# A change to a kernel

A Trainium2 kernel in Tile. Each change is traced through the code before it is run; then its result is given, and at the end why.

## The inputs

From the reference program:

~~~python
kernel_name = 'mk_conv_attn_hybrid_d2_conv_nchw256_f14e14'
~~~

The reference program's inputs, by name, type and shape:

~~~text
x: float32 [1, 256, 64, 64]
L0_conv_Wq: float32 [256, 256]
L0_conv_Wk: float32 [256, 256]
L0_conv_Wv: float32 [256, 256]
L0_conv_Wout: float32 [256, 768]
L0_conv_bout: float32 [256]
L1_attn_w_qkv: float32 [256, 768]
L1_attn_b_qkv: float32 [768]
L1_attn_w_out: float32 [256, 256]
L1_attn_b_out: float32 [256]
L1_ffn_Wr: float32 [256, 8]
L1_ffn_br: float32 [8]
L1_ffn_ln_g: float32 [8, 256]
L1_ffn_ln_b: float32 [8, 256]
L1_ffn_W1: float32 [8, 256, 1024]
L1_ffn_b1: float32 [8, 1024]
L1_ffn_W2: float32 [8, 1024, 256]
L1_ffn_b2: float32 [8, 256]
~~~

## The kernel

This version passes the check below. Parts that the changes do not touch are left out, as marked.

~~~python
from contextlib import ExitStack, nullcontext
import numpy as np
import concourse.bass as bass
import concourse.tile as tile
from concourse import mybir
from concourse._compat import with_exitstack
F32 = mybir.dt.float32
BF16 = mybir.dt.bfloat16
I32 = mybir.dt.int32
AF = mybir.ActivationFunctionType
ALU = mybir.AluOpType
AX = mybir.AxisListType
PSUM = bass.MemoryType.PSUM
P = 128
C = 256
KC = C // P
N = 4096
NT = N // P
CH = 512
NCH = N // CH
IMG = 64
SW = 8
BH = 16
NB = IMG // BH
CELL = SW * SW
D = 32
GRP = 8
REACH = (4, 2, 1)
NW = len(REACH)
# ... lines 30 to 38 stand in the diff
_MCELL0 = [sum(_MCELLS[:i]) for i in range(NW)]
_PARTS = {
# ... lines 41 to 47 stand in the diff
    for _name, _width in _part.items():
        _AT[_name] = slice(_W, _W + _width)
        _W += _width
def constants():
    out = np.zeros((P, _W), np.float32)
    p = np.arange(P)
    out[:, _AT["ident"]] = np.eye(P)
    out[:, _AT["group"]] = (p[:, None] // GRP == p[None, :] // GRP) / GRP
    out[:, _AT["head"]] = p[:, None] // D == np.arange(4)[None, :]
    a, b, c = p[:, None] % SW, p[:, None] // SW, np.arange(SW)[None, :]
    out[:, _AT["xmask"]] = np.concatenate([a >= 0 * c, a >= c, a < c], 1)
    rel = [np.arange(-SW * r, SW * r + BH)[None, :] for r in REACH]
# ... lines 60 to 63 left out
    col = np.arange(D)[None, :]
    out[:, _AT["sums"]] = np.concatenate([col == 4 * n + p[:, None] // D for n in ns], 1)
    y, c = np.divmod(np.arange(CH)[None, :], SW)
    out[:, _AT["before8"]] = (b < y) & (a < c)
    c, y = np.arange(SW)[None, :], np.arange(IMG + 1)[None, :]
    out[:, _AT["sides"]] = np.concatenate(
        [np.concatenate([(a < c) & (b >= 0), BH * m + b < y], 1) for m in range(NB)], 1
    )
    out[:, _AT["rank"]] = NE - np.arange(NE)
    out[:, _AT["iota"]] = np.arange(P)
    out[:, _AT["before"]] = p[:, None] < p[None, :]
# ... lines 75 to 82 stand in the diff
def tile_conv_attn_hybrid(ctx: ExitStack, tc: tile.TileContext, a: dict, out: bass.AP):
    nc = tc.nc
    const = ctx.enter_context(tc.tile_pool(name="const", bufs=1))
    keep = ctx.enter_context(tc.tile_pool(name="keep", bufs=1))
    def psum(name, bufs):
        return tc.tile_pool(name=name, bufs=bufs, space=PSUM)
    def constants_of(part, pool):
        names = list(_PARTS[part])
        first, last = _AT[names[0]].start, _AT[names[-1]].stop
        got = pool.tile([P, last - first], F32, name=f"cst{part}")
        nc.sync.dma_start(got, a["constants"][:, first:last])
        return {x: got[:, _AT[x].start - first : _AT[x].stop - first] for x in names}
    cst = constants_of("", const)
    ident = cst["ident"]
    t = keep.tile([P, NT, C + NE], F32, name="t")
    wr_sum = keep.tile([P, NE], F32, name="wr_sum")
    act = keep.tile([P, KC, N], F32, name="act")
    class Norm:
        def __init__(self, pool, name):
            self.pool = pool
            self.mv = pool.tile([P, NT, 2], F32, name=f"{name}_mv")
            self.rstd = pool.tile([P, NT], F32, name=f"{name}_rstd")
# ... lines 105 to 109 left out
        def begin(self, first, last):
            nc.vector.tensor_scalar_add(self.rstd[:, first:last], self.var[:, first:last], 1e-5)
            nc.scalar.sqrt(self.rstd[:, first:last], self.rstd[:, first:last])
        def end(self, first, last):
            nc.vector.reciprocal(self.rstd[:, first:last], self.rstd[:, first:last])
# ... lines 115 to 125 left out
    less = keep.tile([P, NB], F32, name="less")
    early = act[:, :, 3 * N // 4 : 3 * N // 4 + 3 * C + NE]
    rows6 = keep.tile([6, P], F32, name="bias_rows")
    def first_mean(i):
        mean = norm1.mean[:, i : i + 1]
# ... lines 131 to 133 left out
        var = norm1.var[:, i : i + 1]
# ... lines 135 to 146 left out
    ahead = [lambda: None] + [lambda i=i: first_mean(i) for i in range(NB)]
# ... lines 148 to 155 left out
    def tok(i):
        return slice(P * i, P * (i + 1))
# ... lines 158 to 160 left out
        got = pool.tile([P, n], F32, name=f"{name}_all")
        nc.scalar.dma_start(got, a[name].partition_broadcast(P))
        return got
    def rstd_of(pool, var, n, eps):
        r = pool.tile([P, n], F32, tag="rstd", name="rstd")
        nc.vector.tensor_scalar_add(r, var, eps)
        nc.scalar.sqrt(r, r)
        nc.vector.reciprocal(r, r)
        return r
# ... lines 170 to 181 left out
    def banks(ps):
        return (
            lambda tag="mm": ps.tile([P, CH], F32, tag=tag, name=f"ps_{tag}"),
            lambda: ps.tile([P, 2, CH], F32, tag="two", name="ps_two"),
        )
    with ExitStack() as phase:
        wts = phase.enter_context(tc.tile_pool(name="c_wts", bufs=1))
# ... lines 189 to 192 left out
        big = phase.enter_context(tc.tile_pool(name="c_big", bufs=1))
        dram = phase.enter_context(tc.tile_pool(name="c_dram", bufs=1, space=bass.MemoryType.DRAM))
        def weights(g):
            gs = slice(P * g, P * (g + 1))
            w3 = big.tile([P, KC, 3, P], F32, tag="w3", name="w3")
            for n, name in enumerate(("wqT", "wkT", "wvT")):
                nc.sync.dma_start(w3[:, :, n, :], a[name][:, gs].rearrange("(k p) o -> p k o", p=P))
            return w3
# ... lines 201 to 206 left out
        with (
            tc.tile_pool(name="c_x", bufs=1) as small,
# ... lines 209 to 224 left out
            x = big.tile([P, KC, N], F32, tag="qk", name="x")
# ... lines 226 to 237 left out
            root = wts.tile([P, 1], F32, name="root")
# ... lines 239 to 247 left out
            mean = small.tile([P, KC], F32, name="mean")
            nc.vector.tensor_copy(mean, mean_ps[:, :KC])
            off = small.tile([P, KC], F32, name="off")
# ... lines 251 to 266 left out
        rows = big.tile([P, NB, C // D, 4 * IMG], F32, tag="qk", name="rows")
# ... lines 268 to 422 left out
            qk = big.tile([P, 2, N], F32, tag="qk", name="qk")
# ... lines 424 to 485 left out
        def finish():
            while chores:
                chores.pop(0)()
# ... lines 489 to 492 left out
        turns, latest, owed = [0], [None], [0]
# ... lines 494 to 531 left out
            bank = lambda: ps.tile([P, CH], F32, tag="acc", name="ps_acc", bufs=2)
            score = lambda: ps.tile([P, CH], F32, tag="sc", name="ps_sc", bufs=6)
# ... lines 534 to 544 left out
                    by = work.tile([P, CH], F32, name="by", bufs=4)
# ... lines 546 to 695 left out
        for g in range(KC):
            with tc.tile_pool(name="c_prep", bufs=1) as prep, psum("c_ps1", 2) as ps:
                of = prepare(g, w3, prep, ps)
            if g + 1 < KC:
                w3 = weights(g + 1)
            if g == KC - 1:
                with tc.issue_after(sigmoid[0]):
                    nc.scalar.sqrt(root, ident[:, :1])
                early_weights(early)
                nc.sync.dma_start(rows6[:4], a["L1_attn_b_qkv"][: 2 * C].rearrange("(m p) -> m p", p=P))
                nc.sync.dma_start(rows6[4:], a["L1_attn_b_out"].rearrange("(m p) -> m p", p=P))
            with tc.tile_pool(name="c_work", bufs=1) as work, psum("c_ps2", 1) as ps:
                attend(g, work, ps, *of)
    def to_channels(src, dst, ps):
        tp = ps.tile([P, CH], F32, tag="mm", name="ps_mm")
        for k in range(KC):
            last = nc.tensor.transpose(tp[:, tok(k)], src[:, tok(k)], ident)
        nc.scalar.copy(dst, tp[:, :C].rearrange("p (k n) -> p k n", k=KC))
        return last
# ... lines 715 to 720 stand in the diff
        for name, n in (("L1_ffn_b1", NH), ("L1_ffn_ln_g", KC), ("L1_ffn_ln_b", KC)):
            rw = pool.tile([NE * n, P], F32, name=f"{name}_rows")
            nc.sync.dma_start(rw, a[name].rearrange("e (k p) -> (e k) p", p=P))
            tp = ps.tile([P, CH], F32, tag="mm", name="ps_mm")
            nc.tensor.transpose(tp[:, : NE * n], rw, ident[: NE * n, : NE * n])
            nc.scalar.copy(cols[:, :, at : at + n], tp[:, : NE * n].rearrange("p (e k) -> p e k", e=NE))
            at += n
        nc.sync.dma_start(crows.rearrange("e p n -> p e n"), cols)
    with ExitStack() as phase:
        pool = lambda name, bufs: phase.enter_context(tc.tile_pool(name=name, bufs=bufs))
        big = pool("a_big", 1)
        wts = pool("a_wts", 1)
        small = pool("a_small", 1)
        wo = wts.tile([P, KC, C + NE], F32, name="wo")
        nc.scalar.dma_start(wo[:, :, :C], a["L1_attn_w_out"].rearrange("(k p) o -> p k o", p=P))
        qk = big.tile([P, 2, KC, N], F32, name="qk")
        v = big.tile([P, NT, C], F32, name="v")
        ones = wts.tile([P, D], F32, name="ones")
        nc.gpsimd.memset(ones, 1.0)
        peak = small.tile([P, 2, KC, NCH], F32, name="peak")
        with (
            tc.tile_pool(name="a_in", bufs=1) as win,
            tc.tile_pool(name="a_ln", bufs=2) as work,
# ... lines 744 to 829 left out
                top = small.tile([P, 2, KC], F32, name="top")
                nc.vector.tensor_reduce(top, peak, AX.X, ALU.max)
                most = small.tile([P, KC, 4], F32, name="most")
# ... lines 833 to 861 left out
                    root = small.tile([1, 1], F32, name="root")
# ... lines 863 to 878 left out
            shift = win.tile([P, NT, NE], F32, name="shift")
# ... lines 880 to 894 left out
        with tc.If(tame > 0) as branch:
            with (
                tc.tile_pool(name="a_work", bufs=1) as work,
                tc.tile_pool(name="a_dram", bufs=1, space=bass.MemoryType.DRAM) as dram,
                psum("a_ps1", 1) as ps,
            ):
                def three_banks():
                    return ps.tile([P, 3, CH], F32, tag="three", name="ps_three", bufs=2)
# ... lines 903 to 931 left out
                    one = ps.tile([P, CH], F32, tag="one", name="ps_one")
# ... lines 933 to 970 left out
                        acc_of[r] = ps.tile([P, CH], F32, tag="acc", name="ps_acc")
# ... lines 972 to 985 left out
                def pack(r):
# ... lines 987 to 991 left out
                    some = work.tile([P, CH // D], F32, name="some")
# ... lines 993 to 996 left out
                def turn():
                    some = held.pop()
                    with tc.issue_after(latest[0]):
                        nc.vector.reciprocal(some, some)
                    nc.sync.dma_start(packed(recs), some)
                    rec = work.tile([P, CH], F32, tag="rec", name="rec")
                    for hd in range(4):
                        nc.sync.dma_start(rec[D * hd : D * (hd + 1), :], recs[hd].partition_broadcast(D))
                    held.append(rec)
                def spread(r):
                    qc, g = rounds[r]
                    with tc.issue_after(latest[0]):
# ... lines 1009 to 1014 stand in the diff
                    pr = three_banks()
                    project([pr[:, j] for j in range(n)], tiles, lambda k, i: result(k, i // NB)[:, tok(i % NB)])
                for s, (r, i) in enumerate(places):
                    qc, g = rounds[r]
                    scores(r, i)
# ... lines 1020 to 1026 left out
                        pack(r - 1)
                    if r and i == 17:
                        turn()
                    if r and i == 29:
                        spread(r - 1)
                    if qc and g == KC - 1 and i in (13, 25):
# ... lines 1033 to 1038 stand in the diff
                    by_ones(den, value_sums(last, i), False, False)
                take(last, nc.scalar.copy)
                by_ones(den, buffers[sums_of[last, own]], False, True)
                rec = work.tile([P, CH], F32, tag="rec", name="rec")
                for n in range(CH // P):
                    to = result(KC - 1, NCH - 1)[:, tok(n)]
                    nc.vector.reciprocal(rec[:, tok(n)], den[:, tok(n)])
                    nc.vector.tensor_mul(to, to, rec[:, tok(n)])
                while len(done) < NT:
                    some_projections(2)
        with branch.Else():
            with (
                tc.tile_pool(name="b_big", bufs=1) as bigb,
                tc.tile_pool(name="b_work", bufs=2) as work,
                psum("b_ps", 2) as ps,
            ):
                part = bigb.tile([P, CH // P, NCH], F32, name="part")
# ... lines 1056 to 1058 left out
                for hd in range(2 * 4):
                    g, hs = hd // 4, slice(D * (hd % 4), D * (hd % 4 + 1))
                    nc.vector.tensor_copy(ka[:D, :], qk[hs, 1, g, :])
                    for qc in range(NCH):
# ... lines 1063 to 1066 left out
                                sc = ps.tile([P, CH], F32, tag="sc", name="ps_sc")
# ... lines 1068 to 1072 left out
                        by = ps.tile([P, CH], F32, tag="by", name="ps_by")
# ... lines 1074 to 1077 left out
                        acc = ps.tile([P, CH], F32, tag="acc", name="ps_acc")
                        for i in range(NT):
                            sc = ps.tile([P, CH], F32, tag="sc", name="ps_sc")
# ... lines 1081 to 1083 left out
                            for j, lhsT in enumerate((v[:, i, D * hd : D * (hd + 1)], ones)):
                                nc.tensor.matmul(
                                    acc[D * j : D * (j + 1), :],
                                    lhsT,
                                    pe,
                                    start=i == 0,
                                    stop=i == NT - 1,
                                    skip_group_check=True,
                                )
                        rec = bigb.tile([D, CH], F32, name="rec1")
                        nc.vector.reciprocal(rec, acc[D : 2 * D, :])
# ... lines 1095 to 1110 stand in the diff
        def one(name):
            return small.tile([P, NT], F32, name=name)
# ... lines 1113 to 1185 stand in the diff
            nc.gpsimd.memset(on[:, :, 0], 0.0)
            per_tile = small.tile([P, NE, NT], F32, name="per_tile")
# ... lines 1188 to 1195 stand in the diff
            )
            more = small.tile([P, NE, N // SLOT], F32, name="more")
            nc.vector.tensor_tensor(
                more,
                total.unsqueeze(2).to_broadcast([P, NE, N // SLOT]),
                steps.unsqueeze(1).to_broadcast([P, NE, N // SLOT]),
# ... lines 1202 to 1204 left out
            nc.vector.tensor_reduce(size[:, 0], more, AX.X, ALU.add)
            inside = small.tile([P, NE], F32, name="inside")
# ... lines 1207 to 1209 left out
            ends = small.tile([P, 2, NE], F32, name="ends")
            nc.vector.tensor_tensor_scan(
                ends.rearrange("p n e -> p (n e)"),
                cst["least"],
                size.rearrange("p n e -> p (n e)"),
                0.0,
                op0=ALU.max,
                op1=ALU.add,
            )
            begins = small.tile([P, 2, NE], F32, name="begins")
# ... lines 1220 to 1234 stand in the diff
                nc.vector.tensor_single_scalar(more_slots, ends[:, 1, NE - 1 :], float(USUAL), op=ALU.is_gt)
            row = small.tile([P, NE, NT], F32, name="row")
# ... lines 1237 to 1264 stand in the diff
                    some = lambda v, n: v[:, i8 : i8 + G].unsqueeze(1).to_broadcast([P, n, G])
                    line = r_work.tile([P, P, G], BF16, name="line")
                    made = nc.vector.tensor_tensor(line, some(within, P), counter, ALU.is_equal)
                    piece = r_work.tile([P, 3, NPC, G], BF16, name="piece")
                    nc.vector.tensor_tensor(piece[:, 0], some(which, NPC), counter[:, :NPC], ALU.is_equal)
                    nc.scalar.activation(piece[:, 1], piece[:, 0], AF.Copy, scale=cst["number"])
                    nc.vector.tensor_mul(piece[:, 2], piece[:, 0], some(high, NPC))
                    for i in range(G):
                        nc.tensor.matmul(
                            back[:, : 2 * NPC].rearrange("p (m n) -> p m n", m=2),
                            line[:, :, i],
                            piece[:, 1:, :, i],
                            start=n == 0 and i8 + i == 0,
                            stop=n == 1 and i8 + i == NT - 1,
                        )
# ... lines 1280 to 1378 stand in the diff
            big = pool("o_big", 1)
            work = pool("o_work", 4)
            img = big.tile([P, KC, IMG, IMG], F32, name="img")
            by_band = yrows[: 2 * N, :].rearrange("(n i b p) c -> n b p i c", n=2, b=NB, p=P)
            for b in range(NB):
                for i4 in range(0, NCH, 4):
                    ys = []
                    for n in range(2):
                        ys.append(work.tile([P, 4, C], F32, tag=f"y{n}", name=f"y{n}"))
                        (nc.scalar if n else nc.sync).dma_start(ys[n], by_band[n, b, :, i4 : i4 + 4, :])
                    for i in range(4):
                        at = NB * (i4 + i) + b
# ... lines 1391 to 1425 left out
    got = run_bass_kernel_spmd(nc, [arrays], core_ids=[0])
    return got.results[0]["out"].reshape(f["x"].shape)
~~~

## The check

Each version is built for the chip and then run in the instruction-level simulator with its race detector on. The run must end, and the outputs must be finite and agree with the reference within bounds. A version can fail by a data race, a semaphore race, a deadlock, NaN or inf, wrong values, a read of memory that it has not written, or a refusal by the build. The simulator fills memory that was never written with NaN and refuses most reads of bytes that still belong to an earlier tile. Tile gives a tile its slot at its first write; tiles of one tag take their slots in the order in which the code first writes them, while other ready work may be reordered; a deadlock over slots is found when the kernel is built.

## Change 1, to the kernel above

~~~diff
--- before.py
+++ after.py
@@ -30,9 +30,12 @@
 NE = 8
 HID = 1024
 SLOT = 256
-NS = 2 * N // SLOT
-NU = 2 * NS + NE
+EARLY = 4
+ETILES = 12
+NS = 2 * N // SLOT - EARLY
+NU = 2 * (NS + EARLY) + NE
 USUAL = 2 * NS + NE // 2
+AWAY = 200.0 * P
 TAME = 60.0
 NH = HID // P
 _MCELLS = [2 * r + 2 for r in REACH]
@@ -41,7 +44,7 @@
     "": {"ident": P, "head": 4},
     "c": {"group": P, "xmask": 3 * SW, "ymask": SW * sum(_MCELLS), "ycut": 2 * SW},
     "k": {"sums": NCH // 4 * NW * D, "before8": CH, "sides": NB * (SW + IMG + 1)},
-    "m": {"rank": NE, "iota": P, "before": P, "ones": P, "number": 1, "high": 2 * NT, "spare": NU, "unit": NS + NE, "least": 2 * NE},
+    "m": {"rank": NE, "iota": P, "before": P, "ones": P, "number": 1, "high": 2 * NT, "base": EARLY, "spare_early": 2 * EARLY, "spare": NU, "unit": NU - NS, "least": 2 * NE},
 }
 _AT, _W = {}, 0
 for _part in _PARTS.values():
@@ -75,8 +78,10 @@
     out[:, _AT["ones"]] = 1
     out[:, _AT["number"]] = 1 + p[:, None]
     out[:, _AT["high"]] = np.arange(2 * NT)[None, :]
-    out[:, _AT["spare"]] = 1 + 2 * N + p[:, None] + P * np.arange(NU)[None, :]
-    out[:, _AT["unit"]] = np.concatenate([2 * np.arange(NS), 2 * NS + np.arange(NE)])
+    out[:, _AT["base"]] = 1 + SLOT * np.arange(EARLY)
+    spare = 1 + 2 * N + p[:, None] + P * np.arange(NU + 2 * EARLY)[None, :]
+    out[:, _AT["spare"]], out[:, _AT["spare_early"]] = spare[:, :NU], spare[:, NU:]
+    out[:, _AT["unit"]] = np.concatenate([2 * np.arange(NS), np.arange(2 * NS, NU)])
     out[:, _AT["least"]] = 2 * NS * (np.arange(2 * NE) == NE)
     return out
 @with_exitstack
@@ -715,6 +720,160 @@
     norm2 = Norm(keep, "ln2")
     e_dram = ctx.enter_context(tc.tile_pool(name="e_dram", bufs=1, space=bass.MemoryType.DRAM))
     crows = e_dram.tile([NE, P, NH + 2 * KC], F32, name="crows")
+    zrows = e_dram.tile([N, C], F32, name="zrows")
+    lists = keep.tile([P, 2, 2 * EARLY], I32, name="lists")
+    def rsqrts(x, y, part):
+        bits = y.bitcast(I32)
+        nc.vector.tensor_single_scalar(bits, x.bitcast(I32), 1, op=ALU.arith_shift_right)
+        nc.vector.tensor_scalar(bits, bits, -1.0, float(0x5F3759DF), op0=ALU.mult, op1=ALU.add)
+        for _ in range(3):
+            nc.vector.scalar_tensor_tensor(part, y, -0.5, y, op0=ALU.mult, op1=ALU.mult)
+            nc.vector.tensor_mul(part, part, x)
+            nc.vector.scalar_tensor_tensor(y, part, 1.5, y, op0=ALU.add, op1=ALU.mult)
+    def two_norms(first, last, x, y, part, less):
+        mean, var = (z[:, first:last] for z in (norm2.mean, norm2.var))
+        nc.vector.tensor_scalar_add(x[:, 0], var, 1e-5)
+        nc.vector.scalar_tensor_tensor(x[:, 1], x[:, 0], 1e-5, var, op0=ALU.mult, op1=ALU.add)
+        rsqrts(x, y, part)
+        nc.vector.scalar_tensor_tensor(less, mean, -1.0, y[:, 1], op0=ALU.mult, op1=ALU.mult)
+    def logits(to, first, last, rstd, br):
+        shape = [P, last - first, NE]
+        on_experts = lambda v: v.unsqueeze(2).to_broadcast(shape)
+        on_tiles = lambda v: v.unsqueeze(1).to_broadcast(shape)
+        nc.vector.tensor_mul(to, on_experts(norm2.mean[:, first:last]), on_tiles(wr_sum))
+        nc.vector.tensor_sub(to, t[:, first:last, C:], to)
+        nc.vector.tensor_mul(to, to, on_experts(rstd))
+        nc.vector.tensor_add(to, to, on_tiles(br))
+    def best(hot, most, first, place, logit, rank):
+        shape = list(logit.shape)
+        on_experts = lambda v: v.unsqueeze(2).to_broadcast(shape)
+        nc.vector.tensor_reduce(most, logit, AX.X, ALU.max)
+        nc.vector.tensor_tensor(first, logit, on_experts(most), ALU.is_equal)
+        nc.vector.tensor_mul(first, first, rank.unsqueeze(1).to_broadcast(shape))
+        nc.vector.tensor_reduce(place, first, AX.X, ALU.max)
+        nc.vector.tensor_tensor(hot, first, on_experts(place), ALU.is_equal)
+    def without(logit, hot):
+        nc.vector.scalar_tensor_tensor(logit, hot, -1e30, logit, op0=ALU.mult, op1=ALU.add)
+    def positions(hot, row, at, pos, whole, part, within, which, off):
+        nc.vector.tensor_mul(at, hot, row.rearrange("p e i -> p i e"))
+        nc.vector.tensor_reduce(pos, at, AX.X, ALU.add)
+        if off:
+            nc.vector.tensor_scalar_add(whole, pos, off)
+        else:
+            nc.vector.tensor_copy(whole, pos)
+        nc.vector.tensor_single_scalar(part, whole, P - 1, op=ALU.bitwise_and)
+        nc.vector.tensor_copy(within, part)
+        nc.vector.tensor_single_scalar(whole, whole, 7, op=ALU.arith_shift_right)
+        nc.vector.tensor_copy(which, whole)
+    def rows_of(source, target, low, high, got, second, spare, spares):
+        nc.vector.scalar_tensor_tensor(got, high, float(P), low, op0=ALU.mult, op1=ALU.add)
+        nc.vector.tensor_scalar(second, got, N + 1.0, -float(N), op0=ALU.is_ge, op1=ALU.mult)
+        nc.vector.tensor_add(second, second, got)
+        nc.vector.tensor_scalar(source, second, -1.0, 0.0, op0=ALU.add, op1=ALU.max)
+        nc.vector.scalar_tensor_tensor(spare, got, 0.0, spares, op0=ALU.is_equal, op1=ALU.mult)
+        nc.vector.tensor_add(spare, spare, got)
+        nc.vector.tensor_scalar_add(target, spare, -1.0)
+    def early_routing(spaces, banks):
+        M, E = ETILES, EARLY
+        used = [0] * len(spaces)
+        def cut(*shape, dt=F32):
+            n = int(np.prod(shape))
+            n = n if dt != BF16 else (n + 1) // 2
+            k = next(k for k, z in enumerate(spaces) if used[k] + n <= z.shape[1])
+            z = spaces[k][:, used[k] : used[k] + n]
+            used[k] += n
+            if dt != F32:
+                z = z.bitcast(dt)
+            names = "abc"[: len(shape)]
+            if len(shape) > 1:
+                z = z.rearrange(f"p ({' '.join(names)}) -> p {' '.join(names)}", **dict(zip(names, shape)))
+            return z
+        names = ["rank", "iota", "before", "ones", "number", "high", "base", "spare_early"]
+        first, end = _AT[names[0]].start, _AT[names[-1]].stop
+        room = [cut(P * M // 2) for _ in range(2)]
+        line = [z.bitcast(BF16).rearrange("p (a b) -> p a b", a=P) for z in room]
+        staged = [z[:, : 2 * C].rearrange("p (a b) -> p a b", a=2) for z in room]
+        got = cut(end - first)
+        c = {x: got[:, _AT[x].start - first : _AT[x].stop - first] for x in names}
+        br = cut(NE)
+        counter = cut(P, M, dt=BF16)
+        x, y, part = (cut(2, M) for _ in range(3))
+        less = cut(M)
+        logit, one = cut(M, NE), cut(M, NE)
+        hots = [cut(M, NE) for _ in range(2)]
+        most, place, pos = cut(M), cut(M), cut(M)
+        chosen, on, upto, row, big = (cut(E, M) for _ in range(5))
+        counted = cut(2, E * M)
+        at = cut(M, E)
+        whole, low = (cut(M, dt=I32) for _ in range(2))
+        within, which = ([cut(M, dt=BF16) for _ in range(2)] for _ in range(2))
+        piece = [cut(3, 2 * E, M, dt=BF16) for _ in range(2)]
+        back, gotten, second, spare = cut(2, 2 * E), *(cut(2 * E) for _ in range(3))
+        flat = lambda z: z.rearrange("p e i -> p (e i)")
+        def load():
+            nc.sync.dma_start(got, a["constants"][:, first:end])
+            nc.sync.dma_start(br, a["L1_ffn_br"].partition_broadcast(P))
+            nc.gpsimd.memset(on, 1.0)
+            nc.gpsimd.memset(on[:, :, 0], 0.0)
+            nc.gpsimd.tensor_copy(counter, c["iota"].unsqueeze(2).to_broadcast([P, P, M]))
+        def norms():
+            two_norms(0, M, x, y, part, less)
+        def top_one():
+            logits(logit, 0, M, y[:, 0], br)
+            best(hots[0], most, one, place, logit, c["rank"])
+        def top_two():
+            without(logit, hots[0])
+            best(hots[1], most, one, place, logit, c["rank"])
+            nc.vector.tensor_add(chosen.rearrange("p e i -> p i e"), hots[0][:, :, :E], hots[1][:, :, :E])
+        def count():
+            of = banks(2)
+            for z, by in zip(of, ("before", "ones")):
+                nc.tensor.matmul(z[:, : E * M], c[by], flat(chosen), start=True, stop=True)
+            for n, z in enumerate(of):
+                nc.vector.tensor_copy(counted[:, n], z[:, : E * M])
+        def ranks():
+            before, sums = counted[:, 0], counted[:, 1]
+            nc.vector.tensor_tensor_scan(flat(upto), flat(on), sums, 0.0, op0=ALU.mult, op1=ALU.add)
+            nc.vector.tensor_sub(flat(row), flat(upto), sums)
+            nc.vector.tensor_add(flat(row), before, flat(row))
+            nc.vector.tensor_scalar(big, row, float(SLOT), AWAY, op0=ALU.is_ge, op1=ALU.mult)
+            nc.vector.tensor_add(big, big, c["base"].unsqueeze(2).to_broadcast([P, E, M]))
+            nc.vector.tensor_add(row, row, big)
+        def place_of(n):
+            positions(hots[n][:, :, :E], row, at, pos, whole, low, within[n], which[n], -1.0)
+        def one_hots(n):
+            some = lambda v, k: v.unsqueeze(1).to_broadcast([P, k, M])
+            nc.vector.tensor_tensor(line[n], some(within[n], P), counter, ALU.is_equal)
+            nc.vector.tensor_tensor(piece[n][:, 0], some(which[n], 2 * E), counter[:, : 2 * E], ALU.is_equal)
+            nc.vector.tensor_scalar_mul(piece[n][:, 1], piece[n][:, 0], c["number"])
+            high = c["high"][:, NT * n : NT * n + M]
+            nc.vector.tensor_mul(piece[n][:, 2], piece[n][:, 0], some(high, 2 * E))
+        def invert():
+            (z,) = banks(1)
+            for n in range(2):
+                for i in range(M):
+                    nc.tensor.matmul(
+                        z[:, : 4 * E].rearrange("p (m n) -> p m n", m=2),
+                        line[n][:, :, i],
+                        piece[n][:, 1:, :, i],
+                        start=n == 0 and i == 0,
+                        stop=n == 1 and i == M - 1,
+                    )
+            nc.vector.tensor_copy(back.rearrange("p m n -> p (m n)"), z[:, : 4 * E])
+        def finish():
+            rows_of(lists[:, 0], lists[:, 1], back[:, 0], back[:, 1], gotten, second, spare, c["spare_early"])
+        def scaled(i):
+            to = staged[i // 2 % 2]
+            for j in range(2):
+                at = slice(i + j, i + j + 1)
+                nc.vector.tensor_scalar(
+                    to[:, j], t[:, i + j, :C], y[:, 1, at], less[:, at], op0=ALU.mult, op1=ALU.add
+                )
+            nc.sync.dma_start(zrows[P * i : P * (i + 2), :].rearrange("(i p) c -> p i c", p=P), to)
+        parts = [load, norms, top_one, top_two, count, ranks, lambda: place_of(0), lambda: place_of(1)]
+        parts += [lambda: one_hots(0), lambda: one_hots(1), invert, finish]
+        parts += [lambda i=i: scaled(i) for i in range(0, M, 2)]
+        return parts
     def expert_columns(pool, ps):
         cols = pool.tile([P, NE, NH + 2 * KC], F32, name="cols")
         at = 0
@@ -1009,6 +1168,14 @@
                         nc.vector.tensor_mul(result(g, qc), result(g, qc), held.pop())
                 last = len(rounds) - 1
                 done = []
+                def some_banks(n):
+                    z = three_banks()
+                    return [z[:, k] for k in range(n)]
+                spaces = [qk[:, 0, g, : 4 * CH] for g in range(KC)]
+                early = early_routing(spaces, some_banks)
+                when = [(8, 13), (8, 21), (8, 25), (9, 9), (9, 21), (10, 9), (10, 13), (10, 21), (10, 25), (11, 9), (11, 21), (12, 9)]
+                when += [(12, 13), (12, 21), (12, 25), (13, 9), (13, 21), (14, 9)]
+                early = dict(zip(when, early))
                 def some_projections(n):
                     tiles = list(range(len(done), len(done) + n))
                     done.extend(tiles)
@@ -1033,6 +1200,9 @@
                         some_projections(2)
                     if s < len(places) - 2:
                         add(r, i)
+                    if (r, i) in early:
+                        with tc.issue_after(latest[0]):
+                            early[r, i]()
                 den = three_banks()[:, 0]
                 by_ones(den, buffers[sums_of[last, other]], True, False)
                 for i in (NT - 2, NT - 1):
@@ -1095,16 +1265,16 @@
                         nc.vector.tensor_mul(attnT[hs, g, chunk(qc)], acc[:D, :], rec)
                 for i in range(NT):
                     project([ps.tile([P, CH], F32, tag="sc", name="ps_sc")], [i], lambda k, i: attnT[:, k, tok(i)])
+                one_bank = lambda: ps.tile([P, CH], F32, tag="sc", name="ps_sc")
+                for part in early_routing([qk[:, 0, g, :] for g in range(KC)], lambda n: [one_bank() for _ in range(n)]):
+                    part()
     with ExitStack() as phase:
         pool = lambda name, bufs: phase.enter_context(tc.tile_pool(name=name, bufs=bufs))
         dram = phase.enter_context(tc.tile_pool(name="m_dram", bufs=1, space=bass.MemoryType.DRAM))
         wts = pool("m_wts", 1)
         small = pool("m_small", 1)
-        root = small.tile([1, 1], F32, name="root")
-        nc.scalar.sqrt(root, ident[:1, :1])
         cst.update(constants_of("m", wts))
-        zrows = dram.tile([N, C], F32, name="zrows")
-        yrows = dram.tile([2 * N + NU * P, C], F32, name="yrows")
+        yrows = dram.tile([2 * N + (NU + 2 * EARLY) * P, C], F32, name="yrows")
         br = row_on_all("L1_ffn_br", NE, wts)
         def each(name):
             return small.tile([P, NT, NE], F32, name=name)
@@ -1113,73 +1283,140 @@
         top = [one(f"top{n}") for n in range(2)]
         source = small.tile([P, NU], mybir.dt.int32, name="source")
         target = small.tile([P, NU], mybir.dt.int32, name="target")
-        expert_of = small.tile([P, NS + NE], mybir.dt.int32, name="expert_of")
+        expert_of = small.tile([P, NU - NS], mybir.dt.int32, name="expert_of")
         more_slots = small.tile([P, 1], mybir.dt.int32, name="more_slots")
-        def weights(work, s):
-            e = nc.values_load(
-                expert_of[:1, s : s + 1], engines=(mybir.EngineType.SP,), min_val=0, max_val=NE - 1
-            )
+        def weights(work, slot):
+            early, *units = slot
+            if early is None:
+                s = units[0] // 2 if units[0] < 2 * NS else units[0] - NS
+                e = nc.values_load(
+                    expert_of[:1, s : s + 1], engines=(mybir.EngineType.SP,), min_val=0, max_val=NE - 1
+                )
+                some = lambda z: z[bass.ds(e, 1)]
+            else:
+                some = lambda z: z[early : early + 1]
             w1 = work.tile([P, KC, HID], F32, name="w1", bufs=3)
             w2 = work.tile([P, NH, C], F32, name="w2", bufs=3)
             b2 = work.tile([P, C], F32, name="b2")
             cols = work.tile([P, NH + 2 * KC], F32, name="cols")
-            nc.sync.dma_start(cols, crows[bass.ds(e, 1)].rearrange("o p n -> p (o n)"))
-            nc.sync.dma_start(w1, a["L1_ffn_W1"][bass.ds(e, 1)].rearrange("o (k p) h -> p (o k) h", p=P))
-            nc.sync.dma_start(w2, a["L1_ffn_W2"][bass.ds(e, 1)].rearrange("o (k p) d -> p (o k) d", p=P))
-            nc.sync.dma_start(b2, a["L1_ffn_b2"][bass.ds(e, 1)].rearrange("o d -> (o d)").partition_broadcast(P))
+            nc.sync.dma_start(cols, some(crows).rearrange("o p n -> p (o n)"))
+            nc.sync.dma_start(w1, some(a["L1_ffn_W1"]).rearrange("o (k p) h -> p (o k) h", p=P))
+            nc.sync.dma_start(w2, some(a["L1_ffn_W2"]).rearrange("o (k p) d -> p (o k) d", p=P))
+            nc.sync.dma_start(b2, some(a["L1_ffn_b2"]).rearrange("o d -> (o d)").partition_broadcast(P))
             return w1, w2, b2, cols
         experts = phase.enter_context(ExitStack())
         slot_work = experts.enter_context(tc.tile_pool(name="m_work", bufs=2))
+        slot_ps = experts.enter_context(psum("m_ps", 2))
+        def run(slots, work, ps):
+            def load(slot):
+                of = weights(work, slot)
+                rows, n = (lists[:, 0], P * ETILES) if slot[0] is not None else (source, N)
+                xs = []
+                for q in slot[1:]:
+                    xs.append(work.tile([P, C], F32, name="xs", bufs=4))
+                    nc.gpsimd.indirect_dma_start(
+                        out=xs[-1],
+                        out_offset=None,
+                        in_=zrows[:n, :],
+                        in_offset=bass.IndirectOffsetOnAxis(ap=rows[:, q : q + 1], axis=0),
+                    )
+                return *of, xs
+            def enter(of):
+                *_, cols, xs = of
+                n = P * len(xs)
+                tp = ps.tile([P, KC, SLOT], F32, tag="tp", name="ps_tp")
+                for j in range(len(xs)):
+                    for k in range(KC):
+                        nc.tensor.transpose(tp[:, k, tok(j)], xs[j][:, tok(k)], ident)
+                xe = work.tile([P, KC, SLOT], F32, name="xe")
+                for k in range(KC):
+                    gain, shift = (slice(NH + KC * n + k, NH + KC * n + k + 1) for n in range(2))
+                    nc.vector.tensor_scalar(
+                        xe[:, k, :n],
+                        tp[:, k, :n],
+                        cols[:, gain],
+                        cols[:, shift],
+                        op0=ALU.mult,
+                        op1=ALU.add,
+                    )
+                return xe
+            ahead = load(slots[0])
+            xe = enter(ahead)
+            for slot, after in zip(slots, [*slots[1:], None]):
+                now, x_now, n = ahead, xe, P * len(slot[1:])
+                if after:
+                    ahead = load(after)
+                w1, w2, b2, cols, _ = now
+                hid = work.tile([P, NH, SLOT], F32, name="hid")
+                for m in range(NH):
+                    hp = ps.tile([P, SLOT], F32, tag="hp", name="ps_hp")
+                    for k in range(KC):
+                        nc.tensor.matmul(
+                            hp[:, :n], w1[:, k, tok(m)], x_now[:, k, :n], start=k == 0, stop=k == KC - 1
+                        )
+                    nc.scalar.activation(hid[:, m, :n], hp[:, :n], AF.Gelu, bias=cols[:, m : m + 1])
+                    yield
+                if after:
+                    xe = enter(ahead)
+                to = lists[:, 1] if slot[0] is not None else target
+                for j, q in enumerate(slot[1:]):
+                    yp = ps.tile([P, C], F32, tag="yp", name="ps_yp")
+                    for m in range(NH):
+                        nc.tensor.matmul(yp, hid[:, m, tok(j)], w2[:, m, :], start=m == 0, stop=m == NH - 1)
+                    y = work.tile([P, C], F32, name="y", bufs=4)
+                    nc.vector.tensor_add(y, yp, b2)
+                    nc.gpsimd.indirect_dma_start(
+                        out=yrows[:, :],
+                        out_offset=bass.IndirectOffsetOnAxis(ap=to[:, q : q + 1], axis=0),
+                        in_=y,
+                        in_offset=None,
+                    )
+                    yield
+        usual = [(e, 2 * e, 2 * e + 1) for e in range(EARLY)]
+        for s in range(NS):
+            usual.append((None, 2 * s, 2 * s + 1))
+            if s % (2 * NS // NE) == NS // NE:
+                usual.append((None, 2 * NS + s // (2 * NS // NE)))
+        assert len(usual) == EARLY + NS + USUAL - 2 * NS
+        work_on = run(usual, slot_work, slot_ps)
+        def advance(n):
+            for _ in range(n):
+                next(work_on)
         with ExitStack() as routing:
             pool = lambda name, bufs: routing.enter_context(tc.tile_pool(name=name, bufs=bufs))
-            r_ps = routing.enter_context(psum("r_ps", 2))
+            r_ps = routing.enter_context(psum("r_ps", 1))
             bank, _ = banks(r_ps)
             r_work = pool("r_work", 2)
-            norm = norm2
-            norm.begin(0, NT)
-            norm.end(0, NT)
-            again = one("again")
-            nc.vector.tensor_mul(again, norm.var, norm.rstd)
-            nc.vector.tensor_mul(again, again, norm.rstd)
-            again = rstd_of(small, again, NT, 1e-5)
-            nc.vector.tensor_mul(again, again, norm.rstd)
+            x, y, part = (small.tile([P, 2, NT], F32, name=f"{n}_norms") for n in ("x", "y", "part"))
             less = one("less")
-            nc.vector.scalar_tensor_tensor(less, norm.mean, -1.0, again, op0=ALU.mult, op1=ALU.mult)
+            two_norms(0, NT, x, y, part, less)
+            rstd, again = y[:, 0], y[:, 1]
+            advance(1)
             z = act.rearrange("p k n -> p (k n)").rearrange("p (i c) -> p i c", c=C)
-            for i in range(NT):
+            for i in range(ETILES, NT):
                 nc.scalar.activation(
                     z[:, i, :], t[:, i, :C], AF.Identity, scale=again[:, i : i + 1], bias=less[:, i : i + 1]
                 )
-                if i % 8 == 7:
+                if i % 4 == 3:
                     nc.sync.dma_start(
-                        zrows[P * (i - 7) : P * (i + 1), :].rearrange("(i p) c -> p i c", p=P),
-                        z[:, i - 7 : i + 1, :],
+                        zrows[P * (i - 3) : P * (i + 1), :].rearrange("(i p) c -> p i c", p=P),
+                        z[:, i - 3 : i + 1, :],
                     )
-            on_experts = lambda v: v.unsqueeze(2).to_broadcast([P, NT, NE])
-            on_tiles = lambda v: v.unsqueeze(1).to_broadcast([P, NT, NE])
             logit = each("logit")
-            nc.vector.tensor_mul(logit, on_experts(norm.mean), on_tiles(wr_sum))
-            nc.vector.tensor_sub(logit, t[:, :, C:], logit)
-            nc.vector.tensor_mul(logit, logit, on_experts(norm.rstd))
-            nc.vector.tensor_add(logit, logit, on_tiles(br))
-            rank = on_tiles(cst["rank"])
+            logits(logit, 0, NT, rstd, br)
             hots, most = [], [one(f"most{n}") for n in range(2)]
             for n in range(2):
-                first, hot, place = each(f"first{n}"), each(f"hot{n}"), one(f"place{n}")
-                hots.append(hot)
-                nc.vector.tensor_reduce(most[n], logit, AX.X, ALU.max)
-                nc.vector.tensor_tensor(first, logit, on_experts(most[n]), ALU.is_equal)
-                nc.vector.tensor_mul(first, first, rank)
-                nc.vector.tensor_reduce(place, first, AX.X, ALU.max)
-                nc.vector.tensor_tensor(hot, first, on_experts(place), ALU.is_equal)
+                hots.append(each(f"hot{n}"))
+                best(hots[n], most[n], each(f"first{n}"), one(f"place{n}"), logit, cst["rank"])
                 if n == 0:
-                    nc.vector.scalar_tensor_tensor(logit, hot, -1e30, logit, op0=ALU.mult, op1=ALU.add)
+                    without(logit, hots[0])
             chosen = small.tile([P, NE, NT], F32, name="chosen")
             nc.vector.tensor_add(chosen.rearrange("p e i -> p i e"), hots[0], hots[1])
+            advance(9)
             flat = lambda v: v.rearrange("p e i -> p (e i)")
-            counts = bank()
+            both = bank()
+            counts, sums = (both[:, NE * NT * n : NE * NT * (n + 1)] for n in range(2))
             nc.tensor.matmul(counts[:, : NE * NT], cst["before"], flat(chosen), start=True, stop=True)
-            sums = bank()
             nc.tensor.matmul(sums[:, : NE * NT], cst["ones"], flat(chosen), start=True, stop=True)
             on = small.tile([P, NE, NT], F32, name="on")
             nc.gpsimd.memset(on, 1.0)
@@ -1188,8 +1425,12 @@
             nc.vector.tensor_copy(flat(per_tile), sums[:, : NE * NT])
             upto = small.tile([P, NE, NT], F32, name="upto")
             nc.vector.tensor_tensor_scan(flat(upto), flat(on), flat(per_tile), 0.0, op0=ALU.mult, op1=ALU.add)
+            gone = small.tile([P, NE], F32, name="gone")
+            nc.gpsimd.memset(gone, 0.0)
+            nc.vector.tensor_scalar_min(gone[:, :EARLY], upto[:, :EARLY, ETILES - 1], float(SLOT))
             iota = cst["iota"]
-            total = upto[:, :, NT - 1]
+            total = small.tile([P, NE], F32, name="total")
+            nc.vector.tensor_sub(total, upto[:, :, NT - 1], gone)
             steps = small.tile([P, N // SLOT], F32, name="steps")
             nc.vector.tensor_scalar(
                 steps, iota[:, : N // SLOT], float(SLOT), float(P), op0=ALU.mult, op1=ALU.add
@@ -1220,15 +1461,17 @@
             nc.vector.tensor_sub(begins, ends, size)
             nc.vector.tensor_sub(begins[:, 1], begins[:, 1], ends[:, 0])
             nc.vector.tensor_scalar_mul(begins, begins, float(P))
+            nc.vector.tensor_sub(begins[:, 0], begins[:, 0], gone)
+            nc.vector.tensor_add(inside, inside, gone)
             def owners():
-                past = small.tile([P, NS + NE, 2 * NE], F32, name="past")
+                past = small.tile([P, NU - NS, 2 * NE], F32, name="past")
                 nc.vector.tensor_tensor(
                     past,
-                    cst["unit"].unsqueeze(2).to_broadcast([P, NS + NE, 2 * NE]),
-                    ends.rearrange("p n e -> p (n e)").unsqueeze(1).to_broadcast([P, NS + NE, 2 * NE]),
+                    cst["unit"].unsqueeze(2).to_broadcast([P, NU - NS, 2 * NE]),
+                    ends.rearrange("p n e -> p (n e)").unsqueeze(1).to_broadcast([P, NU - NS, 2 * NE]),
                     ALU.is_ge,
                 )
-                owner = small.tile([P, NS + NE], F32, name="owner")
+                owner = small.tile([P, NU - NS], F32, name="owner")
                 nc.vector.tensor_reduce(owner, past, AX.X, ALU.add)
                 nc.vector.tensor_copy(expert_of, owner)
                 nc.vector.tensor_single_scalar(expert_of, expert_of, NE - 1, op=ALU.bitwise_and)
@@ -1237,28 +1480,27 @@
             nc.vector.tensor_sub(row, upto, per_tile)
             nc.vector.tensor_add(flat(row), counts[:, : NE * NT], flat(row))
             by_tile = lambda v: v.unsqueeze(2).to_broadcast([P, NE, NT])
+            off = small.tile([P, EARLY, ETILES], F32, name="off")
+            nc.vector.tensor_scalar(
+                off, row[:, :EARLY, :ETILES], float(SLOT), AWAY, op0=ALU.is_lt, op1=ALU.mult
+            )
             rest = small.tile([P, NE, NT], F32, name="rest")
             nc.vector.tensor_tensor(rest, row, by_tile(inside), ALU.is_ge)
             nc.vector.tensor_mul(rest, rest, by_tile(begins[:, 1]))
             nc.vector.tensor_add(row, row, by_tile(begins[:, 0]))
             nc.vector.tensor_add(row, row, rest)
+            nc.vector.tensor_add(row[:, :EARLY, :ETILES], row[:, :EARLY, :ETILES], off)
+            advance(10)
             NPC = NU
             G = 8
             counter = r_work.tile([P, P, G], BF16, name="counter", bufs=1)
             nc.gpsimd.tensor_copy(counter, iota.unsqueeze(2).to_broadcast([P, P, G]))
-            back = bank("acc")
+            back = r_ps.tile([P, CH], F32, tag="acc", name="ps_acc", bufs=1)
             for n in range(2):
-                at = each(f"at{n}")
-                nc.vector.tensor_mul(at, hots[n], row.rearrange("p e i -> p i e"))
                 pos = one(f"pos{n}")
-                nc.vector.tensor_reduce(pos, at, AX.X, ALU.add)
-                whole, part = (small.tile([P, NT], I32, name=f"{x}{n}") for x in ("whole", "part"))
+                whole, low = (small.tile([P, NT], I32, name=f"{x}{n}") for x in ("whole", "part"))
                 which, within = (small.tile([P, NT], BF16, name=f"{x}{n}") for x in ("which", "within"))
-                nc.vector.tensor_copy(whole, pos)
-                nc.vector.tensor_single_scalar(part, whole, P - 1, op=ALU.bitwise_and)
-                nc.vector.tensor_copy(within, part)
-                nc.vector.tensor_single_scalar(whole, whole, 7, op=ALU.arith_shift_right)
-                nc.vector.tensor_copy(which, whole)
+                positions(hots[n], row, each(f"at{n}"), pos, whole, low, within, which, 0)
                 high = small.tile([P, NT], BF16, name=f"high{n}")
                 nc.gpsimd.tensor_copy(high, cst["high"][:, NT * n : NT * (n + 1)])
                 for i8 in range(0, NT, G):
@@ -1280,99 +1522,27 @@
                     if n == 0 and i8 == G:
                         with tc.issue_after(made.ins):
                             owners()
+                    advance(1)
+            advance(2)
             for n in range(2):
                 nc.vector.tensor_sub(top[n], most[n], most[1 - n])
-                nc.scalar.activation(top[n], top[n], AF.Sigmoid)
             high = small.tile([P, NPC], F32, name="high")
             nc.vector.tensor_copy(high, back[:, NPC : 2 * NPC])
-            got = small.tile([P, NPC], F32, name="got")
-            nc.vector.scalar_tensor_tensor(got, high, float(P), back[:, :NPC], op0=ALU.mult, op1=ALU.add)
-            second = small.tile([P, NPC], F32, name="second")
-            nc.vector.tensor_scalar(second, got, N + 1.0, -float(N), op0=ALU.is_ge, op1=ALU.mult)
-            nc.vector.tensor_add(second, second, got)
-            nc.vector.tensor_scalar(source, second, -1.0, 0.0, op0=ALU.add, op1=ALU.max)
-            spare = small.tile([P, NPC], F32, name="spare")
-            nc.vector.scalar_tensor_tensor(
-                spare, got, 0.0, cst["spare"], op0=ALU.is_equal, op1=ALU.mult
-            )
-            nc.vector.tensor_add(spare, spare, got)
-            nc.vector.tensor_scalar_add(target, spare, -1.0)
-        def run(slots, work, ps):
-            def load(slot):
-                of = weights(work, slot[0] // 2 if slot[0] < 2 * NS else slot[0] - NS)
-                xs = []
-                for q in slot:
-                    xs.append(work.tile([P, C], F32, name="xs", bufs=4))
-                    nc.gpsimd.indirect_dma_start(
-                        out=xs[-1],
-                        out_offset=None,
-                        in_=zrows[:, :],
-                        in_offset=bass.IndirectOffsetOnAxis(ap=source[:, q : q + 1], axis=0),
-                    )
-                return *of, xs
-            def enter(of):
-                *_, cols, xs = of
-                n = P * len(xs)
-                tp = ps.tile([P, KC, SLOT], F32, tag="tp", name="ps_tp")
-                for j in range(len(xs)):
-                    for k in range(KC):
-                        nc.tensor.transpose(tp[:, k, tok(j)], xs[j][:, tok(k)], ident)
-                xe = work.tile([P, KC, SLOT], F32, name="xe")
-                for k in range(KC):
-                    gain, shift = (slice(NH + KC * n + k, NH + KC * n + k + 1) for n in range(2))
-                    nc.vector.tensor_scalar(
-                        xe[:, k, :n],
-                        tp[:, k, :n],
-                        cols[:, gain],
-                        cols[:, shift],
-                        op0=ALU.mult,
-                        op1=ALU.add,
-                    )
-                return xe
-            ahead = load(slots[0])
-            xe = enter(ahead)
-            for slot, after in zip(slots, [*slots[1:], None]):
-                now, x_now, n = ahead, xe, P * len(slot)
-                if after:
-                    ahead = load(after)
-                w1, w2, b2, cols, _ = now
-                hid = work.tile([P, NH, SLOT], F32, name="hid")
-                for m in range(NH):
-                    hp = ps.tile([P, SLOT], F32, tag="hp", name="ps_hp")
-                    for k in range(KC):
-                        nc.tensor.matmul(
-                            hp[:, :n], w1[:, k, tok(m)], x_now[:, k, :n], start=k == 0, stop=k == KC - 1
-                        )
-                    nc.scalar.activation(hid[:, m, :n], hp[:, :n], AF.Gelu, bias=cols[:, m : m + 1])
-                if after:
-                    xe = enter(ahead)
-                for j, q in enumerate(slot):
-                    yp = ps.tile([P, C], F32, tag="yp", name="ps_yp")
-                    for m in range(NH):
-                        nc.tensor.matmul(yp, hid[:, m, tok(j)], w2[:, m, :], start=m == 0, stop=m == NH - 1)
-                    y = work.tile([P, C], F32, name="y", bufs=4)
-                    nc.vector.tensor_add(y, yp, b2)
-                    nc.gpsimd.indirect_dma_start(
-                        out=yrows[:, :],
-                        out_offset=bass.IndirectOffsetOnAxis(ap=target[:, q : q + 1], axis=0),
-                        in_=y,
-                        in_offset=None,
-                    )
-        usual = []
-        for s in range(NS):
-            usual.append((2 * s, 2 * s + 1))
-            if s % (2 * NS // NE) == NS // NE:
-                usual.append((2 * NS + s // (2 * NS // NE),))
-        assert len(usual) == NS + USUAL - 2 * NS
-        run(usual, slot_work, experts.enter_context(psum("m_ps", 2)))
+            got, second, spare = (small.tile([P, NPC], F32, name=x) for x in ("got", "second", "spare"))
+            rows_of(source, target, back[:, :NPC], high, got, second, spare, cst["spare"])
+        for _ in work_on:
+            pass
         experts.close()
+        for n in range(2):
+            nc.scalar.activation(top[n], top[n], AF.Sigmoid)
         more_slots = nc.values_load(more_slots[:1, :1], min_val=0, max_val=1)
         with (
             tc.If(more_slots > 0),
             tc.tile_pool(name="m_more", bufs=2) as work,
             psum("m_ps2", 2) as ps,
         ):
-            run([(q,) for q in range(USUAL, NU)], work, ps)
+            for _ in run([(None, q) for q in range(USUAL, NU)], work, ps):
+                pass
         with ExitStack() as ending:
             pool = lambda name, bufs: ending.enter_context(tc.tile_pool(name=name, bufs=bufs))
             ps = ending.enter_context(psum("o_ps", 4))
~~~

### Trace

1. Hunks in order.
- Constants: `NS`, `NU`, `USUAL`, new `EARLY`, `ETILES`, `AWAY`; part "m" gains `base` and `spare_early`, and `unit` is resized.
- Helpers: `zrows` moves to `e_dram`; `lists` goes into `keep`; `rsqrts`, `two_norms`, `best`, `positions`, `rows_of` and `early_routing` are new.
- True branch: 18 parts run at chosen `(r, i)`, with scratch in `qk[:, 0, g, : 4 * CH]` and PSUM tag "three".
- Else branch: the same parts, PSUM tag "sc".
- Phase m: `yrows` grows; `run` becomes a generator with tags tp, hp, yp, interleaved with routing; `r_ps` goes to one buffer.
- Late routing: `gone` and `off` exclude the early rows. The sigmoid moves past the experts.

2. Constants. NS = 32-4 = 28, NU = 2*32+8 = 72, USUAL = 60. `unit` has 28 + (72-56) = 44 columns, equal to NU-NS. In `weights`, unit 54 gives column 27, 56 gives 28, and 71 gives 43. In `usual`, 2*NS//NE = 7 and NS//NE = 3, so s = 3, 10, 17, 24 add units 56 to 59. The length is 4+28+4 = 36 and the assert wants 36. The spare array has 80 columns: 72, then 8. The largest spare target is 8192+127+128*79 = 18431, and `yrows` has 8192+80*128 = 18432 rows. In range.

3. Does the scratch fit in two spaces of 2048 words? Two rooms of 768 give 1536. `got` is 8+128+128+128+1+64+4+8 = 469, giving 2005; `br` 2013. `counter` is 768 words and goes to space 1. `x` (24) brings space 0 to 2037. `y` and `part` bring space 1 to 816, `less` to 828 (2037+12 = 2049 misses by one). Then logit/one 1020, hots 1212, three vectors 1248, five of 48 1488, `counted` 1584, `at` 1632, whole/low 1656. One 6-word bf16 cut fits space 0 (2043), three go to space 1 (1674). Pieces bring it to 1962, `back` 1978, three of 8 2002. Both stay within 2048, so `next` finds a space each time.

4. Are those bytes free at (8,13)? If round r is chunk r//2, q chunks 0 to 3 end with r = 7, and four chunks are 4*CH columns. The old results of chunk 3 are still live: `spread` of round 7 runs at (8,29), and its projections at (9,13) and (9,25). Were `result(g, qc)` a view of that q area, the load would destroy it. The definition of `result` stands in omitted lines, so this stays an unclosed risk and not a finding.

5. Are the early inputs ready? `some_projections(2)` runs at i = 13 and 25 for odd r from 3, so r = 3, 5, 7 give 12 tiles, exactly ETILES. `norms` comes at (8,21). Parts number 12 + 6 = 18; `when` has 12 + 6 = 18 entries, so the zip drops none. `staged` overlays `line`, but `scaled` is created after `invert`, in the same tile, so the overlap is a tracked write after read.

6. `rsqrts`: shift, then -bits + 0x5F3759DF in fp32. The Trainium skill says integer operands are exact only below 2^24, so the seed loses low bits. Its start error of a few percent shrinks under three Newton steps to fp32 level. `x[:, 1]` = var + 1e-5*(var+1e-5) is the square of the reciprocal of the former product of two rstd values. Both routings use the same operations on the same `t` and statistics, so their choices agree.

7. Early positions. For expert e, rank k < 256: pos = k+1+256e, minus 1, so `which` lies in 0..7. A token with no expert below 4 has pos 0, hence -1: `which` = -1 matches nothing. Rank 256 gets 25600 more, so `which` is at least 202, matching none of 8. A bf16 rounding of such values cannot reach 0..7. `invert` writes 16 columns in one group with start once and stop once.

8. Late complement. `gone` = min(count in 12 tiles, 256), zero for e ≥ 4. `off` marks row < 256 in tiles 0..11 of those experts: the same set. The lowest marked value is about 25600-256 = 25344, with `which` 198, beyond 72. For others, row-gone is the remaining rank, and row-gone+begin adds it to the expert's begin. `begins[:, 1]` is formed before the subtraction, and `inside` gains `gone`, so the first single row lands at its unit. With no early rows taken, pairs may pass unit 56; each unit ≥ 56 has its own owner column and at most 64+8 = 72 units are needed. Complete.

9. Does the generator read `source` or `expert_of` before they are written? A pair slot yields 8+2 = 10 times. Advances are 1+9+10+8+2 = 30: slots 0, 1, 2. Slot 2 loads slot 3, which is early (`some(z)` static, rows from `lists`). Slot 4, the first late one, loads when slot 3 starts, on yield 31, inside `for _ in work_on`, after `rows_of(source, ...)` and `owners()`.

10. `zrows` coverage: early `scaled(i)` for i = 0,2,...,10 writes rows 0..1535; early gathers read `zrows[:1536]`. Late writes at i = 15, 19, ..., 31 cover 12..31. Late gathers are written in code after these. The parts stand in both If branches, so `lists` is written either way.

11. PSUM. m_ps: tp, hp, yp of one bank each, twice = 6; r_ps: mm and acc once = 2; total 8, the limit. `counts` and `sums` now share a bank, 256 columns each, both start=True. The Trainium skill states that first_mm clears only bits, not data, over the bank; the first group is already complete and nothing accumulates after it. Its data stays.

12. Slots. "three" has 2 buffers and each early part takes one, released by a vector copy that depends only on earlier work. Else takes two "sc" of two, both released by copies. "xs" has 4: two slots of two, released by transposes in `enter`. "hp" drains by the activation. No cycle shows.

13. Operands. `rows_of` late has one PSUM input, `back`; high is in SBUF. GpSimd touches only SBUF. `top` sits in `small`, so the sigmoid after `experts.close()` still finds it. SBUF growth is 64 bytes in `keep` and roughly 1 to 2 KiB in phase m; the full total cannot be formed.

14. Weighing. No fault follows from the printed lines. The riskiest new access is the late gather against `source`, closed by the count of 30 advances before slot 4 loads. The open point is where `result` keeps chunk 3 when the scratch is taken; that would give wrong values. The forecast is a pass.

Verdict before the run: it passes the check (chance of passing: 80 in 100).

### Result

The version passed the check.

## Why change 1 passed

A near version was refused by the build:

~~~text
ValueError: Not enough space for pool "r_ps" with 6 kb per partition, max_allocated=0 in MemoryType.PSUM. There was 2 banks left
  Pool allocated at kernel.py:1387
  line 1595, in kernel: tile_conv_attn_hybrid(tc, aps, out)
~~~

From that version to this one:

~~~diff
--- before.py
+++ after.py
@@ -1311,5 +1311,5 @@
             def load(slot):
                 of = weights(work, slot)
-                rows = lists[:, 0] if slot[0] is not None else source
+                rows, n = (lists[:, 0], P * ETILES) if slot[0] is not None else (source, N)
                 xs = []
                 for q in slot[1:]:
@@ -1318,5 +1318,5 @@
                         out=xs[-1],
                         out_offset=None,
-                        in_=zrows[:, :],
+                        in_=zrows[:n, :],
                         in_offset=bass.IndirectOffsetOnAxis(ap=rows[:, q : q + 1], axis=0),
                     )
@@ -1385,5 +1385,5 @@
         with ExitStack() as routing:
             pool = lambda name, bufs: routing.enter_context(tc.tile_pool(name=name, bufs=bufs))
-            r_ps = routing.enter_context(psum("r_ps", 2))
+            r_ps = routing.enter_context(psum("r_ps", 1))
             bank, _ = banks(r_ps)
             r_work = pool("r_work", 2)
@@ -1415,7 +1415,7 @@
             advance(9)
             flat = lambda v: v.rearrange("p e i -> p (e i)")
-            counts = bank()
+            both = bank()
+            counts, sums = (both[:, NE * NT * n : NE * NT * (n + 1)] for n in range(2))
             nc.tensor.matmul(counts[:, : NE * NT], cst["before"], flat(chosen), start=True, stop=True)
-            sums = bank()
             nc.tensor.matmul(sums[:, : NE * NT], cst["ones"], flat(chosen), start=True, stop=True)
             on = small.tile([P, NE, NT], F32, name="on")
~~~

The tightest place is PSUM while routing overlaps the experts. `slot_ps`, opened with `psum("m_ps", 2)`, holds tags tp, hp and yp, each one 2 KiB bank deep and two buffers wide: 6 of 8 banks. `r_ps` must fit in the other two. With `psum("r_ps", 1)` it holds one "mm" bank and one "acc" bank (`bufs=1`), so 8 in all.

The near version had `psum("r_ps", 2)`: two "mm" plus one "acc" is 3 banks. That is the message's "6 kb per partition" against "2 banks left".

One "mm" buffer is enough only because `both = bank()` carries `counts` and `sums` as two 256-column halves. With two separate `bank()` tiles, `counts` would hold the single slot until `nc.vector.tensor_add(flat(row), counts...)`, and that add needs `per_tile`, which is copied from `sums`; `sums` could then never take the slot (not run). The second `start=True` clears the bank's written bits, not its data, by the Trainium skill, and no later matmul adds to `counts`.

The deciding rule is the 8-bank PSUM limit, from a skill page and the message. The other real risk, a gather through an unwritten `source`, is closed by the 30 advances: slot 4 loads on the 31st.

On a chip. No chip run of this version is shown, and a pass in the simulator leaves that open.

The trace in hindsight. The forecast was right. Step 11 decided it: 6 + 2 = 8 banks, with `counts` and `sums` in one bank. Step 9 recounts to 1+9+10+8+2 = 30.

Step 12 is false in "each early part takes one": of the 18 parts only `count` and `invert` call `banks`, so 2 take a "three" tile.

Step 4 rested on the left-out `result`; the pass settles that for the simulator if the run took the `tc.If(tame > 0)` branch, which is not shown, since lost chunk 3 results would then have shown as wrong values. Step 5 took the order of `rounds` from left-out lines. Step 13 left the full SBUF total open; the build settles that it fits.

To carry over. When a change keeps one PSUM pool open while another is used, add the banks of every tag times its buffers across both pools against 8, then check that tiles sharing a reduced tag need not be live together.
